# A change to a kernel

A Trainium2 kernel in Tile. Each change is traced through the code before it is run; then its result is given, and at the end why.

## The inputs

From the reference program:

~~~python
kernel_name = 'mk_gnn_ffn_d2_gnn_r32_a70c26'
~~~

The reference program's inputs, by name, type and shape:

~~~text
x: float32 [3125, 256]
src: int32 [50000]
dst: int32 [50000]
L0_gnn_W1_l: float32 [256, 256]
L0_gnn_b1: float32 [256]
L0_gnn_W1_r: float32 [256, 256]
L0_gnn_W2_l: float32 [256, 256]
L0_gnn_b2: float32 [256]
L0_gnn_W2_r: float32 [256, 256]
L0_gnn_W3: float32 [256, 256]
L0_gnn_b3: float32 [256]
L0_ffn_gate_w: float32 [256, 16]
L0_ffn_gate_b: float32 [16]
L0_ffn_w1: float32 [16, 256, 512]
L0_ffn_w2: float32 [16, 256, 512]
L0_ffn_w3: float32 [16, 512, 256]
L1_gnn_W_static: float32 [3, 64, 64]
L1_gnn_b_static: float32 [3, 64]
L1_gnn_W1: float32 [256, 128]
L1_gnn_b1: float32 [128]
L1_gnn_W2: float32 [128, 64]
L1_gnn_b2: float32 [64]
L1_gnn_W_aggr: float32 [256, 256]
L1_gnn_b_aggr: float32 [256]
L1_ffn_Wg: float32 [256, 8]
L1_ffn_bg: float32 [8]
L1_ffn_W1: float32 [8, 256, 512]
L1_ffn_b1: float32 [8, 512]
L1_ffn_W2: float32 [8, 512, 256]
L1_ffn_b2: float32 [8, 256]
~~~

## The kernel

This version passes the check below. Parts that the changes do not touch are left out, as marked.

~~~python
from contextlib import ExitStack
import concourse.bass as bass
import concourse.tile as tile
from concourse import mybir
from concourse.masks import make_identity
from concourse._compat import with_exitstack
F32 = mybir.dt.float32
F32R = mybir.dt.float32r
BF16 = mybir.dt.bfloat16
F16 = mybir.dt.float16
I32 = mybir.dt.int32
AF = mybir.ActivationFunctionType
OP = mybir.AluOpType
AX = mybir.AxisListType
P = 128
N = 3125
D = 256
E = 50000
NT = (N + P - 1) // P
NP = NT * P
LAST = N - (NT - 1) * P
PW = 512
TPP = PW // P
PANELS = [(c, min(PW, NP - c)) for c in range(0, NP, PW)]
EP = 125
NCH = E // EP
G = 4
KG = 3
CD = 64
ER = 64
NER = (E + ER - 1) // ER
KE = (NER + P - 1) // P
WN = 8
WR = 4
NW = NP // WN
UW = (N + WN - 1) // WN
NC = NW * WR // 2
NF = (N + P - 1) // P * WN
EPS = 1e-5
@with_exitstack
def kernel_body(ctx: ExitStack, tc: tile.TileContext, a, out: bass.AP):
    nc = tc.nc
    consts = ctx.enter_context(tc.tile_pool(name="consts", bufs=1))
    keep = ctx.enter_context(tc.tile_pool(name="keep", bufs=1))
    big = ctx.enter_context(tc.tile_pool(name="big", bufs=2))
    work = ctx.enter_context(tc.tile_pool(name="work", bufs=2))
    dram = ctx.enter_context(tc.tile_pool(name="dram", bufs=1, space=bass.MemoryType.DRAM))
    psum = ctx.enter_context(tc.tile_pool(name="psum", bufs=1, space=bass.MemoryType.PSUM))
    def ps_wide(name):
        return psum.tile([P, 2, PW], F32, tag="wide", name=name, bufs=2)
    def ps_one(name, shape):
        return psum.tile(shape, F32, tag="one", name=name, bufs=4)
    first_layer = ctx.enter_context(ExitStack())
    rows0 = first_layer.enter_context(tc.tile_pool(name="rows0", bufs=2))
    def load_x():
        x = rows0.tile([P, NT, D], F32, tag="rows", name="x")
        nc.vector.memset(x[:, NT - 1, :], 0.0)
        for t0 in range(0, NT - 1, 8):
            nc.sync.dma_start(
                x[:, t0 : t0 + 8, :],
                a["x"][t0 * P : (t0 + 8) * P, :].rearrange("(t p) d -> p t d", p=P),
            )
        nc.sync.dma_start(x[:LAST, NT - 1, :], a["x"][(NT - 1) * P :, :])
        return x
    x = load_x()
    ident = consts.tile([P, P], F32, name="ident")
    make_identity(nc, ident)
    eps = consts.tile([P, 1], F32, name="eps")
    nc.vector.memset(eps, EPS)
    iota = consts.tile([P, P], F32, name="iota")
    nc.gpsimd.iota(iota, pattern=[[1, P]], base=0, channel_multiplier=0, allow_small_or_imprecise_dtypes=True)
    def row_of(pool, name, n):
        t = pool.tile([P, n], F32, name=f"row_{name}")
        ap = a[name]
        nc.scalar.dma_start(t, bass.AP(tensor=ap.tensor, offset=ap.offset, ap=[[0, P], [1, n]]))
        return t
    def weight(pool, name, n):
        t = pool.tile([P, D // P, n], F32, name=f"w_{name}")
        nc.scalar.dma_start(t, a[name].rearrange("(k p) n -> p k n", p=P))
        return t
    at = dram.tile([NP + 1, NP], F32, name="at")
    deg = keep.tile([P, NT], F32, name="deg")
    NR = NP + P
    xnd0, xnd1, xb0, xb1 = (dram.tile([NR, D], F32, name=n) for n in ("xnd0", "xnd1", "xb0", "xb1"))
    behind = consts.tile([P, D], F32, name="behind")
    nc.vector.memset(behind, 0.0)
    for t in (xnd0, xnd1, xb0, xb1):
        nc.scalar.dma_start(t[NP:, :], behind)
    def build_sorted(meanwhile):
        flag = keep.tile([1, 1], I32, name="flag")
        with ExitStack() as c:
            gl = c.enter_context(tc.tile_pool(name="sl", bufs=1))
            begin = c.enter_context(ExitStack())
            gk = begin.enter_context(tc.tile_pool(name="sk", bufs=1))
            si = gk.tile([P, KE, ER], I32, name="ssi")
            di = gk.tile([P, KE, ER], I32, name="sdi")
            nc.vector.memset(si[:, KE - 1, :], 0)
            nc.vector.memset(di[:, KE - 1, :], 5 * NP)
            full, rows, rest = (KE - 1) * P * ER, (E - (KE - 1) * P * ER) // ER, E % ER
            for t, name, q in ((si, "src", nc.sync), (di, "dst", nc.scalar)):
                q.dma_start(t[:, : KE - 1, :], a[name][:full].rearrange("(k p c) -> p k c", p=P, c=ER))
                q.dma_start(t[:rows, KE - 1, :], a[name][full : E - rest].rearrange("(p c) -> p c", c=ER))
                q.dma_start(t[rows : rows + 1, KE - 1, :rest], a[name][E - rest :].rearrange("(o c) -> o c", o=1))
            def iota_of(name, shape, pattern, base=0, mult=0, dtype=F32):
                t = (gk if dtype is F32 else gl).tile(shape, dtype, name=name)
                nc.gpsimd.iota(t, pattern=pattern, base=base, channel_multiplier=mult, allow_small_or_imprecise_dtypes=True)
                return t
            start = iota_of("start", [P, NW], [[WN, NW]])
            rowof = iota_of("rowof", [P, KE], [[P, KE]], mult=1)
            win = iota_of("win", [P, NW, 2], [[1, NW], [0, 2]])
            io_key = iota_of("io_key", [P, NF, 4], [[1, NF], [0, 4]], dtype=F16)
            io_lo = iota_of("io_lo", [P, P, 4], [[1, P], [0, 4]], dtype=F16)
            io_rel = iota_of("io_rel", [P, WN, 4], [[1, WN], [0, 4]], dtype=F16)
            ones16 = gk.tile([P, P], F16, name="ones16")
            nc.vector.memset(ones16, 1.0)
            first = gk.tile([P, KE], F32, name="first")
            nc.vector.tensor_copy(first, di[:, :, 0])
            prow = ps_one("prow", [P, NW])
            for k in range(KE):
                cmp = gk.tile([P, NW], F16, name="cmp", bufs=2)
                nc.vector.tensor_scalar(cmp, start, first[:, k : k + 1], None, op0=OP.is_gt)
                nc.tensor.matmul(prow, ones16, cmp, start=(k == 0), stop=(k == KE - 1))
            row0 = gk.tile([P, NW], F32, name="row0")
            nc.vector.tensor_scalar(row0, prow, -1.0, 0.0, op0=OP.add, op1=OP.max)
            want = gk.tile([P, 2, NW, WR // 2], F32, name="want")
# ... lines 126 to 128 left out
            ti = gk.tile([P, KE, ER], I32, name="ti")
            rel_i = gk.tile([P, KE, ER], I32, name="rel_i")
            dig = [gk.tile([P, KE, ER], F16, name=f"dig{i}") for i in range(4)]
# ... lines 132 to 139 left out
            sel = big.tile([P, KE, 2, NC], F16, tag="cols", name="sel")
# ... lines 141 to 147 left out
            for i in (2, 0, 1, 3):
# ... lines 149 to 156 left out
                if i == 2:
                    off = gk.tile([P, 2, hc], F32, name="off")
# ... lines 159 to 163 left out
                t = gl.tile([P, NC], F16, name=f"got{i}")
# ... lines 165 to 171 left out
            def onehot(t, io, at_, nb):
                v = at_.rearrange("p (b c) -> p b c", c=4)
                n = io.shape[1]
                nc.vector.tensor_tensor(
                    t, io[:, None, :, :].to_broadcast([P, nb, n, 4]), v[:, :, None, :].to_broadcast([P, nb, n, 4]),
                    OP.is_equal,
                )
            ohr = big.tile([P, WR // 2, NW, WN], F16, tag="cols", name="ohr")
# ... lines 180 to 192 left out
            ones = gk.tile([P, P], F32, name="ones32")
# ... lines 194 to 196 left out
            total = gk.tile([1, 1], F32, name="total")
# ... lines 198 to 201 left out
            gw = c.enter_context(tc.tile_pool(name="sw", bufs=2))
            for t in range(NT):
                stage = gw.tile([P, NT, P], F32, name="stage")
                if t == NT - 1:
                    nc.gpsimd.memset(stage, 0.0)
                for w0 in range(t * P // WN, min((t + 1) * P // WN, UW), 4):
                    q0 = w0 * WR // 2
                    ohk = gw.tile([P, 2, NF, 4], F16, name="ohk")
                    onehot(ohk, io_key, key[:, q0 : q0 + 8], 2)
                    ohl = gw.tile([P, 2, P, 4], F16, name="ohl")
# ... lines 212 to 230 left out
    def build_graph():
        with ExitStack() as c:
            gk = c.enter_context(tc.tile_pool(name="gk", bufs=1))
            gw = c.enter_context(tc.tile_pool(name="gw", bufs=3))
            si = gk.tile([EP, NCH], I32, name="si")
            di = gk.tile([EP, NCH], I32, name="di")
# ... lines 237 to 239 left out
            zero = gk.tile([P, zw], F32, name="zero")
# ... lines 241 to 247 left out
            hi = gk.tile([EP, NCH], F32, name="hi")
            lo = gk.tile([EP, NCH], F32, name="lo")
            key = gk.tile([EP, NCH], F32, name="key")
# ... lines 251 to 257 left out
            col = gk.tile([P, P], F32, name="col")
            nc.gpsimd.iota(col, pattern=[[1, P]], base=0, channel_multiplier=-1, allow_small_or_imprecise_dtypes=True)
            before = gk.tile([P, P], F32, name="before")
            nc.vector.tensor_scalar(before, col, 0.0, None, op0=OP.is_lt)
            aside = gk.tile([P, 1], F32, name="aside")
# ... lines 263 to 265 left out
            for g in range(NCH // G):
# ... lines 267 to 274 left out
                same = gw.tile([EP, G, EP], F32, name="same")
# ... lines 276 to 281 left out
                earlier = gw.tile([EP, G, EP], F32, name="earlier")
# ... lines 283 to 285 left out
                count = gw.tile([EP, G], F32, name="count", bufs=4)
                late = gw.tile([EP, G], F32, name="late")
                nc.vector.tensor_reduce(count, same, AX.X, OP.add)
                nc.vector.tensor_reduce(late, earlier, AX.X, OP.max)
                move = gw.tile([EP, G], F32, name="move")
                nc.vector.tensor_scalar(move, kg, -1.0, aside[:EP], op0=OP.mult, op1=OP.add)
                nc.vector.tensor_mul(move, move, late)
                place = gw.tile([EP, G], I32, name="place", bufs=4)
                nc.vector.tensor_add(place, move, kg)
                for q in range(G):
                    nc.gpsimd.indirect_dma_start(
# ... lines 297 to 299 left out
                        in_offset=None,
                        compute_op=OP.add,
                    )
                oh_lo = gw.tile([EP, G, P], BF16, name="oh_lo")
# ... lines 304 to 309 left out
                oh_hi = gw.tile([EP, G, NT], BF16, name="oh_hi")
# ... lines 311 to 316 left out
                for q in range(G):
                    c_ = g * G + q
                    nc.tensor.matmul(pdeg, oh_lo[:, q, :], oh_hi[:, q, :], start=(c_ == 0), stop=(c_ == NCH - 1))
            nc.vector.tensor_copy(deg, pdeg)
    def normalize(dst, t0, n):
        mv = work.tile([P, TPP, 2], F32, name="mv")
        st = work.tile([P, TPP, 6], F32, name="st")
        for i in range(n):
            nc.vector.bn_stats(st[:, i, :], x[:, t0 + i, :])
            nc.vector.bn_aggr(mv[:, i, :], st[:, i, :])
        rstd = work.tile([P, TPP], F32, name="rstd")
        nc.scalar.activation(rstd[:, :n], mv[:, :n, 1], AF.Sqrt, bias=eps)
        nc.vector.reciprocal(rstd[:, :n], rstd[:, :n])
        for i in range(n):
            nc.vector.tensor_scalar(
                dst[:, i, :], x[:, t0 + i, :], mv[:, i, 0:1], rstd[:, i : i + 1], op0=OP.subtract, op1=OP.mult
            )
    def transpose_tile(dst, src):
        pt = ps_one("pt", [P, D // P, P])
        for k in range(D // P):
            nc.tensor.transpose(pt[:, k, :], src[:, k * P : (k + 1) * P], ident)
        nc.scalar.copy(dst, pt)
    def tiles_of(c0, w):
        return range(c0 // P, (c0 + w) // P)
    def norm_panel(xnT, c0, w, xn=None, to=None, hl=None):
        ts_ = tiles_of(c0, w)
        if xn is None:
            rows = work.tile([P, TPP, D], F32, name="rows")
        else:
            rows = xn[:, ts_[0] : ts_[-1] + 1, :]
        normalize(rows, ts_[0], len(ts_))
        for i, t in enumerate(ts_):
            transpose_tile(xnT[:, :, t * P : (t + 1) * P], rows[:, i, :])
            if hl is not None:
                split(hl, t, rows[:, i, :])
        if to is not None:
            nc.sync.dma_start(to[c0 : c0 + w, :].rearrange("(t p) d -> p t d", p=P), rows[:, : len(ts_), :])
    def product(ps, lhs, rhs, start=True, stop=True):
        for k in range(D // P):
            nc.tensor.matmul(
                ps, lhs[:, k, :], rhs[:, k, :], start=(start and k == 0), stop=(stop and k == D // P - 1)
            )
    def stream(loads, c0, w):
        for k0 in range(0, NT, KG):
            n = min(KG, NT - k0)
            blk = loads.tile([P, KG, PW], F32, tag="at", name="blk")
            nc.sync.dma_start(
                blk[:, :n, :w], at[k0 * P : (k0 + n) * P, c0 : c0 + w].rearrange("(k p) c -> p k c", p=P)
            )
            for k in range(n):
                yield k0 + k, blk[:, k, :w]
    def top2(s, n, small):
        def first_max(v, i):
            m = small.tile([P, NT], F32, name=f"m{i}")
            nc.vector.tensor_reduce(m, v, AX.X, OP.max)
            hit = small.tile([P, NT, n], F32, name=f"hit{i}")
            nc.vector.tensor_tensor(hit, v, m[:, :, None].to_broadcast([P, NT, n]), OP.is_equal)
            nc.vector.scalar_tensor_tensor(
                hit, hit, -float(P), iota[:, None, :n].to_broadcast([P, NT, n]), op0=OP.mult, op1=OP.add
            )
            at_ = small.tile([P, NT], F32, name=f"at{i}")
            nc.vector.tensor_reduce(at_, hit, AX.X, OP.min)
            nc.vector.tensor_scalar(at_, at_, float(P), None, op0=OP.add)
            oh = small.tile([P, NT, n], F32, name=f"oh{i}")
            nc.vector.tensor_tensor(
                oh,
                iota[:, None, :n].to_broadcast([P, NT, n]),
                at_[:, :, None].to_broadcast([P, NT, n]),
                OP.is_equal,
            )
            return m, oh
        m1, oh1 = first_max(s, 1)
        rest = small.tile([P, NT, n], F32, name="rest")
        nc.vector.scalar_tensor_tensor(rest, oh1, -3e38, s, op0=OP.mult, op1=OP.add)
        m2, oh2 = first_max(rest, 2)
        return m1, oh1, m2, oh2
    def scores(small, xnT, w, bias, n):
        s = small.tile([P, NT, n], F32, name="scores")
        for t in range(NT):
            pg = ps_one("pg", [P, n])
            product(pg, xnT[:, :, t * P : (t + 1) * P], w)
            nc.vector.tensor_add(s[:, t, :], pg, bias)
        return s
    def split(hl, t, row):
        nc.gpsimd.tensor_copy(hl[:, 0, t, :], row)
        nc.gpsimd.tensor_sub(hl[:, 1, t, :], row, hl[:, 0, t, :].bitcast(F32))
    xn = rows0.tile([P, 2, NT, D], F32R, tag="rows", name="xn0")
    xn0T = []
    def first_norms():
        xn0T.append(big.tile([P, D // P, NP], F32, tag="cols", name="xn0T"))
        for c0, w in PANELS:
            norm_panel(xn0T[0], c0, w, hl=xn)
    flag = build_sorted(first_norms)
    xnT = xn0T[0]
    counted = nc.values_load(flag, min_val=0, max_val=1)
    with tc.If(counted == 0):
        build_graph()
    rdeg = keep.tile([P, NT], F32, name="rdeg")
    nc.vector.tensor_scalar(rdeg, deg, 1.0, None, op0=OP.max)
    nc.vector.reciprocal(rdeg, rdeg)
    dinv = keep.tile([P, NT], F32, name="dinv")
    nc.vector.tensor_scalar(dinv, deg, 1.0, 1e-12, op0=OP.add, op1=OP.max)
    nc.scalar.activation(dinv, dinv, AF.Sqrt)
    nc.vector.reciprocal(dinv, dinv)
    def sage(loads, cw, hl, cols, wl, bl, wr, done):
        for c0, w in PANELS:
            pa = ps_wide("pa")
            for k, blk in stream(loads, c0, w):
                for m in range(D // P):
                    for i in range(2):
                        nc.tensor.matmul(
                            pa[:, m, :w], hl[:, i, k, m * P : (m + 1) * P], blk.bitcast(F32R),
                            start=(k == 0 and i == 0), stop=(k == NT - 1 and i == 1),
                        )
            agg = cw.tile([P, D // P, PW], F32, name="agg", bufs=2)
            nc.vector.tensor_copy(agg[:, 0, :w], pa[:, 0, :w])
            nc.scalar.copy(agg[:, 1, :w], pa[:, 1, :w])
            for t in tiles_of(c0, w):
                o = t * P - c0
                pr = ps_one("pr", [P, D])
                product(pr, cols[:, :, t * P : (t + 1) * P], wr)
                pl = ps_one("pl", [P, D])
                product(pl, agg[:, :, o : o + P], wl)
                h = cw.tile([P, D], F32, name="h", bufs=2)
                nc.vector.tensor_add(h, pr, bl)
                nc.vector.scalar_tensor_tensor(h, pl, rdeg[:, t : t + 1], h, op0=OP.mult, op1=OP.add)
                done(t, h)
            yield c0, w
    with ExitStack() as c:
        loads = c.enter_context(tc.tile_pool(name="loads0", bufs=3))
        cw = c.enter_context(tc.tile_pool(name="cw0", bufs=1))
        w1l, w1r = weight(cw, "L0_gnn_W1_l", D), weight(cw, "L0_gnn_W1_r", D)
        w2l, w2r, w3 = weight(cw, "L0_gnn_W2_l", D), weight(cw, "L0_gnn_W2_r", D), weight(cw, "L0_gnn_W3", D)
        b1, b2, b3 = row_of(cw, "L0_gnn_b1", D), row_of(cw, "L0_gnn_b2", D), row_of(cw, "L0_gnn_b3", D)
        h1 = rows0.tile([P, 2, NT, D], F32R, tag="rows", name="h1")
        h1T = big.tile([P, D // P, NP], F32, tag="cols", name="h1T")
        def done1(t, h):
            nc.scalar.activation(h, h, AF.Relu)
            transpose_tile(h1T[:, :, t * P : (t + 1) * P], h)
            split(h1, t, h)
        for _ in sage(loads, cw, xn, xnT, w1l, b1, w1r, done1):
            pass
        x = load_x()
        xnT = big.tile([P, D // P, NP], F32, tag="cols", name="xn1T")
        def done2(t, h):
            nc.scalar.activation(h, h, AF.Relu)
            hT = cw.tile([P, D // P, P], F32, name="hT", bufs=2)
            transpose_tile(hT, h)
            po = ps_one("po", [P, D])
            product(po, hT, w3)
            nc.vector.tensor_add(x[:, t, :], x[:, t, :], b3)
            nc.vector.tensor_add(x[:, t, :], x[:, t, :], po)
        for c0, w in sage(loads, cw, h1, h1T, w2l, b2, w2r, done2):
            norm_panel(xnT, c0, w, to=xnd0)
            ts_ = tiles_of(c0, w)
            nc.sync.dma_start(
                xb0[c0 : c0 + w, :].rearrange("(t p) d -> p t d", p=P), x[:, ts_[0] : ts_[-1] + 1, :]
            )
    first_layer.close()
    nodes = ctx.enter_context(tc.tile_pool(name="nodes", bufs=1))
    tri = consts.tile([P, P], F32, name="tri")
    nc.gpsimd.iota(tri, pattern=[[1, P]], base=0, channel_multiplier=-1, allow_small_or_imprecise_dtypes=True)
    nc.vector.tensor_scalar(tri, tri, 0.0, None, op0=OP.is_gt)
    ones = consts.tile([P, P], F32, name="ones")
    nc.vector.memset(ones, 1.0)
    pcol = consts.tile([P, 1], F32, name="pcol")
    nc.gpsimd.iota(pcol, pattern=[[1, 1]], base=0, channel_multiplier=1, allow_small_or_imprecise_dtypes=True)
    valid = consts.tile([P, 1], F32, name="valid")
    nc.vector.tensor_scalar(valid, pcol, float(LAST), None, op0=OP.is_lt)
    node1 = consts.tile([P, NT], F32, name="node1")
    nc.gpsimd.iota(node1, pattern=[[P, NT]], base=1, channel_multiplier=1, allow_small_or_imprecise_dtypes=True)
    spare = consts.tile([P, 1], F32, name="spare")
    nc.vector.tensor_scalar(spare, pcol, float(N + 1), None, op0=OP.add)
    def blocks_of(n_exp):
        return (2 * N + n_exp * (P - 1)) // P
    def route(small, ohs, gates, n_exp):
        nb = blocks_of(n_exp)
        both = small.tile([P, NT, n_exp], F32, name="both")
        for oh in ohs:
            nc.vector.tensor_scalar(oh[:, NT - 1, :], oh[:, NT - 1, :], valid, None, op0=OP.mult)
        nc.vector.tensor_add(both, ohs[0], ohs[1])
        w = NT * n_exp
        flat = both.rearrange("p t e -> p (t e)")
        pt = ps_one("prefix", [P, w])
        nc.tensor.matmul(pt, tri, flat, start=True, stop=True)
        rank = small.tile([P, NT, n_exp], F32, name="rank")
        nc.vector.tensor_copy(rank.rearrange("p t e -> p (t e)"), pt)
        pc = ps_one("totals", [P, w])
        nc.tensor.matmul(pc, ones, flat, start=True, stop=True)
        run = [small.tile([P, NT, n_exp], F32, name=f"run{i}") for i in range(2)]
        nc.vector.tensor_copy(run[0].rearrange("p t e -> p (t e)"), pc)
# ... lines 508 to 515 left out
        cnt = small.tile([P, n_exp], F32, name="cnt")
        nc.vector.tensor_scalar(cnt, run[:, NT - 1, :], float(P - 1), None, op0=OP.add)
        cnti = small.tile([P, n_exp], I32, name="cnti")
        nc.vector.tensor_copy(cnti, cnt)
        nc.vector.tensor_single_scalar(cnti, cnti, 7, op=OP.arith_shift_right)
        nblk = small.tile([P, n_exp], F32, name="nblk")
        nc.vector.tensor_copy(nblk, cnti)
        ends = [small.tile([P, n_exp], F32, name=f"ends{i}") for i in range(2)]
# ... lines 524 to 530 left out
        first = small.tile([P, n_exp], F32, name="first")
        nc.vector.tensor_sub(first, ends, nblk)
        nc.vector.tensor_scalar(first, first, float(P), None, op0=OP.mult)
        nc.vector.tensor_add(rank, rank, first[:, None, :].to_broadcast([P, NT, n_exp]))
        past = small.tile([1, nb, n_exp], F32, name="past")
# ... lines 536 to 541 left out
        exp = small.tile([1, nb], F32, name="exp")
        nc.vector.tensor_reduce(exp, past, AX.X, OP.add)
        expi = keep.tile([1, nb], I32, name=f"expi{n_exp}")
        nc.vector.tensor_scalar(expi, exp, float(n_exp - 1), None, op0=OP.min)
        pi = ps_one("rows", [P, 2, nb])
        for c, oh in enumerate(ohs):
            at_ = small.tile([P, NT, n_exp], F32, name="at_", bufs=2)
            nc.vector.tensor_mul(at_, oh, rank)
            pos = small.tile([P, NT], F32, name="pos", bufs=2)
            nc.vector.tensor_reduce(pos, at_, AX.X, OP.add)
            posi = small.tile([P, NT], I32, name="posi", bufs=2)
            nc.vector.tensor_copy(posi, pos)
            low = small.tile([P, NT], I32, name="low", bufs=2)
            nc.vector.tensor_single_scalar(low, posi, P - 1, op=OP.bitwise_and)
            nc.vector.tensor_single_scalar(posi, posi, 7, op=OP.arith_shift_right)
            lowf = small.tile([P, NT], F32, name="lowf", bufs=2)
# ... lines 558 to 561 left out
            for t in range(NT):
                row = small.tile([P, P], F32, name="row", bufs=3)
                nc.vector.tensor_scalar(row, iota, lowf[:, t : t + 1], None, op0=OP.is_equal)
                what = small.tile([P, 2, nb], F32, name="what", bufs=3)
# ... lines 566 to 580 left out
        none = small.tile([P, nb], F32, name="none")
        nc.vector.tensor_scalar(none, pi[:, 0, :], 0.0, spare, op0=OP.is_equal, op1=OP.mult)
        idx = keep.tile([P, nb], I32, name=f"idx{n_exp}")
        nc.vector.scalar_tensor_tensor(idx, none, -1.0, pi[:, 0, :], op0=OP.add, op1=OP.add)
        gate = keep.tile([P, nb], F32, name=f"gate{n_exp}")
        nc.vector.tensor_copy(gate, pi[:, 1, :])
        return idx, gate, expi
    def experts(hids, wts, xnd, xb, n_exp, idx, gate, expi, w_in, b_in, w_out, act):
        n_in, n_hid = len(w_in), w_out.shape[1] // P
        sent = []
        def begin(b):
# ... lines 592 to 596 left out
            for i, src in enumerate(w_in):
                wt = wts.tile([P, D // P, n_hid * P], F32, name=f"win{i}")
                nc.sync.dma_start(wt, src[bass.ds(e, 1)].rearrange("o (k p) n -> p (o k) n", p=P))
                win.append(wt)
            wo = wts.tile([P, n_hid, D], F32, name="wout")
            sent.append(nc.sync.dma_start(wo, w_out[bass.ds(e, 1)].rearrange("o (k p) n -> p (o k) n", p=P)))
            bi = None
            if b_in is not None:
                bi = wts.tile([P, n_hid * P], F32, name="bin")
                nc.sync.dma_start(bi, b_in[bass.ds(e, 1)].to_broadcast([P, n_hid * P]))
            xg = hids.tile([P, D], F32, name="xg", bufs=4)
# ... lines 608 to 612 left out
        def hidden(b, win, bi, xg):
            xT = hids.tile([P, D // P, P], F32, name="xT")
            transpose_tile(xT, xg)
            ph = ps_wide("ph")
            for i in range(n_in):
                for k in range(D // P):
                    nc.tensor.matmul(ph[:, i, :], xT[:, k, :], win[i][:, k, :], start=(k == 0), stop=(k == D // P - 1))
            hid = hids.tile([P, n_hid * P], F32, name="hid")
            act(hid, ph, bi)
            return hid
        def finish(b, hid, wo):
            pt = ps_one("hT", [P, n_hid, P])
            for j in range(n_hid):
                nc.tensor.transpose(pt[:, j, :], hid[:, j * P : (j + 1) * P], ident)
            hT = hids.tile([P, n_hid, P], F32, name="hTs")
            half = n_hid // 2
            nc.scalar.copy(hT[:, :half, :], pt[:, :half, :])
            nc.vector.tensor_copy(hT[:, half:, :], pt[:, half:, :])
            po = ps_one("pe", [P, D])
            for j in range(n_hid):
                nc.tensor.matmul(po, hT[:, j, :], wo[:, j, :], start=(j == 0), stop=(j == n_hid - 1))
            y = hids.tile([P, D], F32, name="y", bufs=3)
            nc.vector.tensor_scalar(y, po, gate[:, b : b + 1], None, op0=OP.mult)
            nc.gpsimd.indirect_dma_start(
                out=xb[:, :], out_offset=bass.IndirectOffsetOnAxis(ap=idx[:, b : b + 1], axis=0),
                in_=y, in_offset=None, compute_op=OP.add,
            )
        nb = blocks_of(n_exp)
        ahead = [begin(0), begin(1)]
        last = None
        for b in range(nb):
# ... lines 644 to 648 left out
            if b + 2 < nb:
                ahead.append(begin(b + 2))
        finish(*last)
    def store_panel(dst, rows, c0, w):
        nc.sync.dma_start(dst[c0 : c0 + w, :].rearrange("(t p) d -> p t d", p=P), rows)
    NE0 = 16
    xn2T = big.tile([P, D // P, NP], F32, tag="cols", name="xn2T")
    with ExitStack() as c:
        small = c.enter_context(tc.tile_pool(name="small0", bufs=1))
        cw = small
        gw0 = weight(cw, "L0_ffn_gate_w", NE0)
        gb0 = row_of(cw, "L0_ffn_gate_b", NE0)
        s = scores(small, xnT, gw0, gb0, NE0)
        red = small.tile([P, NT], F32, name="red")
        nc.vector.tensor_reduce(red, s, AX.X, OP.max)
        nc.vector.tensor_sub(s, s, red[:, :, None].to_broadcast([P, NT, NE0]))
        nc.scalar.activation(s, s, AF.Exp)
        nc.vector.tensor_reduce(red, s, AX.X, OP.add)
        nc.vector.reciprocal(red, red)
        nc.vector.tensor_mul(s, s, red[:, :, None].to_broadcast([P, NT, NE0]))
        m1, oh1, m2, oh2 = top2(s, NE0, small)
        nc.vector.tensor_add(red, m1, m2)
        nc.vector.reciprocal(red, red)
        nc.vector.tensor_mul(m1, m1, red)
        nc.vector.tensor_mul(m2, m2, red)
        idx, gate, expi = route(small, [oh1, oh2], [m1, m2], NE0)
    with ExitStack() as c:
        hids = c.enter_context(tc.tile_pool(name="hids0", bufs=2))
        wts = c.enter_context(tc.tile_pool(name="wts0", bufs=3))
        def silu_gate(hid, ph, bi):
            nc.scalar.activation(hid, ph[:, 0, :], AF.Silu)
            nc.vector.tensor_mul(hid, hid, ph[:, 1, :])
        experts(
            hids, wts, xnd0, xb0, NE0, idx, gate, expi,
            [a["L0_ffn_w1"], a["L0_ffn_w2"]], None, a["L0_ffn_w3"], silu_gate,
        )
    x = nodes.tile([P, NT, D], F32, name="x1")
    xn2 = nodes.tile([P, NT, D], F32, name="xn2")
    for c0, w in PANELS:
        ts_ = tiles_of(c0, w)
        nc.sync.dma_start(x[:, ts_[0] : ts_[-1] + 1, :], xb0[c0 : c0 + w, :].rearrange("(t p) d -> p t d", p=P))
        norm_panel(xn2T, c0, w, xn2)
    with ExitStack() as c:
        loads = c.enter_context(tc.tile_pool(name="loads1", bufs=3))
        cw = c.enter_context(tc.tile_pool(name="cw1", bufs=1))
        gp = c.enter_context(tc.tile_pool(name="gp", bufs=1))
        gw = c.enter_context(tc.tile_pool(name="gw1", bufs=2))
        ws = cw.tile([CD, 3, CD], F32, name="ws")
        nc.scalar.dma_start(ws, a["L1_gnn_W_static"].rearrange("i p q -> p i q"))
        bs = row_of(cw, "L1_gnn_b_static", 3 * CD)
        wd1 = weight(cw, "L1_gnn_W1", P)
        bd1 = cw.tile([P, 1], F32, name="bd1")
        nc.scalar.dma_start(bd1, a["L1_gnn_b1"].rearrange("(p o) -> p o", o=1))
        wd2 = cw.tile([P, CD], F32, name="wd2")
        nc.scalar.dma_start(wd2, a["L1_gnn_W2"])
        bd2 = row_of(cw, "L1_gnn_b2", CD)
        wa = weight(cw, "L1_gnn_W_aggr", D)
        ba = row_of(cw, "L1_gnn_b_aggr", D)
        g = gp.tile([P, NT, CD], F32, name="g", bufs=2)
        for t in range(NT):
            nc.vector.tensor_scalar(g[:, t, :], xn2[:, t, :CD], dinv[:, t : t + 1], None, op0=OP.mult)
        for i in range(3):
            nxt = gp.tile([P, NT, CD], F32, name="g", bufs=2)
            for c0, w in PANELS:
                pc = ps_wide("pc")
                for k, blk in stream(loads, c0, w):
                    nc.tensor.matmul(pc[:CD, 0, :w], g[:, k, :], blk, start=(k == 0), stop=False)
                for t in tiles_of(c0, w):
                    o = t * P - c0
                    nc.tensor.matmul(pc[:CD, 0, o : o + P], g[:, t, :], ident, start=False, stop=(o + P == w))
                gT = gw.tile([CD, PW], F32, tag="panel", name="gT")
                nc.scalar.copy(gT[:, :w], pc[:CD, 0, :w])
                for t in tiles_of(c0, w):
# ... lines 722 to 724 left out
                    v = gw.tile([P, CD], F32, name="v")
# ... lines 726 to 733 left out
        xnT = big.tile([P, D // P, NP], F32, tag="cols", name="xn3T")
        for c0, w in PANELS:
# ... lines 736 to 740 left out
            e1 = gw.tile([P, PW], F32, tag="panel", name="e1")
            nc.scalar.activation(e1[:, :w], pe1[:, 0, :w], AF.Gelu, bias=bd1)
            for t in tiles_of(c0, w):
                o = t * P - c0
                pd = ps_one("pd", [P, CD])
                for k0 in range(0, NT, KG * TPP):
                    n = min(KG * TPP, NT - k0)
                    row = loads.tile([P, KG, PW], F32, tag="at", name="row").rearrange("p a b -> p (a b)")
                    nc.sync.dma_start(row[:, : n * P], at[t * P : (t + 1) * P, k0 * P : (k0 + n) * P])
                    for j0 in range(k0, k0 + n, TPP):
                        js = range(j0, min(j0 + TPP, NT))
                        pb = ps_wide("pb")[:, 0, :]
                        for j in js:
                            nc.tensor.transpose(
                                pb[:, (j - j0) * P : (j - j0 + 1) * P], row[:, (j - k0) * P : (j - k0 + 1) * P], ident
                            )
                        bt = gw.tile([P, PW], F32, name="bt", bufs=3)
                        m = len(js) * P
                        if j0 // TPP % 2:
                            nc.scalar.copy(bt[:, :m], pb[:, :m])
                        else:
                            nc.vector.tensor_copy(bt[:, :m], pb[:, :m])
                        for j in js:
                            nc.tensor.matmul(
                                pd, bt[:, (j - j0) * P : (j - j0 + 1) * P], xn2[:, j, :CD],
                                start=(j == 0), stop=(j == NT - 1),
                            )
                pw = ps_one("pw", [P, CD])
                nc.tensor.matmul(pw, e1[:, o : o + P], wd2, start=True, stop=True)
                full = gw.tile([P, D], F32, name="full")
                nc.vector.tensor_add(full[:, :CD], pw, bd2)
                nc.vector.tensor_mul(full[:, :CD], full[:, :CD], pd)
                nc.vector.tensor_add(full[:, :CD], full[:, :CD], g[:, t, :])
                nc.gpsimd.tensor_copy(full[:, CD:], xn2[:, t, CD:])
                fT = gw.tile([P, D // P, P], F32, name="fT")
                transpose_tile(fT, full)
                po = ps_one("po", [P, D])
                product(po, fT, wa)
                nc.vector.tensor_add(x[:, t, :], x[:, t, :], ba)
                nc.vector.tensor_add(x[:, t, :], x[:, t, :], po)
            norm_panel(xnT, c0, w, to=xnd1)
    NE1 = 8
    with ExitStack() as c:
        small = c.enter_context(tc.tile_pool(name="small1", bufs=1))
        cw = small
        gw1 = weight(cw, "L1_ffn_Wg", NE1)
        gb1 = row_of(cw, "L1_ffn_bg", NE1)
        b2e = small.tile([NE1, D], F32, name="b2e")
        nc.scalar.dma_start(b2e, a["L1_ffn_b2"])
        s = scores(small, xnT, gw1, gb1, NE1)
        _, oh1, _, oh2 = top2(s, NE1, small)
        for t in range(NT):
            pm = ps_one("pm", [NE1, P])
            nc.tensor.matmul(pm, oh1[:, t, :], ident, start=True, stop=False)
            nc.tensor.matmul(pm, oh2[:, t, :], ident, start=False, stop=True)
            mT = work.tile([NE1, P], F32, name="mT")
            nc.scalar.copy(mT, pm)
            pb2 = ps_one("pb2", [P, D])
            nc.tensor.matmul(pb2, mT, b2e, start=True, stop=True)
            nc.vector.tensor_add(x[:, t, :], x[:, t, :], pb2)
        for c0, w in PANELS:
            ts_ = tiles_of(c0, w)
            store_panel(xb1, x[:, ts_[0] : ts_[-1] + 1, :], c0, w)
        idx, gate, expi = route(small, [oh1, oh2], None, NE1)
    with ExitStack() as c:
        hids = c.enter_context(tc.tile_pool(name="hids1", bufs=2))
        wts = c.enter_context(tc.tile_pool(name="wts1", bufs=3))
        def gelu(hid, ph, bi):
            nc.vector.tensor_add(hid, ph[:, 0, :], bi)
            nc.scalar.activation(hid, hid, AF.Gelu)
        experts(
            hids, wts, xnd1, xb1, NE1, idx, gate, expi, [a["L1_ffn_W1"]], a["L1_ffn_b1"], a["L1_ffn_W2"], gelu,
        )
    nc.sync.dma_start(out, xb1[:N, :])
_INS = [
    "x", "src", "dst",
    "L0_gnn_W1_l", "L0_gnn_b1", "L0_gnn_W1_r", "L0_gnn_W2_l", "L0_gnn_b2", "L0_gnn_W2_r", "L0_gnn_W3", "L0_gnn_b3",
    "L0_ffn_gate_w", "L0_ffn_gate_b", "L0_ffn_w1", "L0_ffn_w2", "L0_ffn_w3",
    "L1_gnn_W_static", "L1_gnn_b_static", "L1_gnn_W1", "L1_gnn_b1", "L1_gnn_W2", "L1_gnn_b2",
    "L1_gnn_W_aggr", "L1_gnn_b_aggr",
    "L1_ffn_Wg", "L1_ffn_bg", "L1_ffn_W1", "L1_ffn_b1", "L1_ffn_W2", "L1_ffn_b2",
]
def kernel(**inputs):
# ... lines 824 to 828 left out
    for name in _INS:
        v = _np.ascontiguousarray(inputs[name])
        arrays[f"in_{name}_dram"] = v
        args[name] = nc.dram_tensor(
            f"in_{name}_dram", v.shape, mybir.dt.from_np(v.dtype), kind="ExternalInput"
        ).ap()
    out = nc.dram_tensor("out_0_dram", (N, D), F32, kind="ExternalOutput").ap()
# ... lines 836 to 840 left out
~~~

## The check

Each version is built for the chip and then run in the instruction-level simulator with its race detector on. The run must end, and the outputs must be finite and agree with the reference within bounds. A version can fail by a data race, a semaphore race, a deadlock, NaN or inf, wrong values, a read of memory that it has not written, or a refusal by the build. The simulator fills memory that was never written with NaN and refuses most reads of bytes that still belong to an earlier tile. Tile gives a tile its slot at its first write; tiles of one tag take their slots in the order in which the code first writes them, while other ready work may be reordered; a deadlock over slots is found when the kernel is built.

## Change 1, to the kernel above

~~~diff
--- before.py
+++ after.py
@@ -37,6 +37,8 @@
 NC = NW * WR // 2
 NF = (N + P - 1) // P * WN
 EPS = 1e-5
+NE0 = 16
+NE1 = 8
 @with_exitstack
 def kernel_body(ctx: ExitStack, tc: tile.TileContext, a, out: bass.AP):
     nc = tc.nc
@@ -82,7 +84,7 @@
     deg = keep.tile([P, NT], F32, name="deg")
     NR = NP + P
     xnd0, xnd1, xb0, xb1 = (dram.tile([NR, D], F32, name=n) for n in ("xnd0", "xnd1", "xb0", "xb1"))
-    behind = consts.tile([P, D], F32, name="behind")
+    behind = work.tile([P, TPP, D], F32, name="rows")[:, 0, :]
     nc.vector.memset(behind, 0.0)
     for t in (xnd0, xnd1, xb0, xb1):
         nc.scalar.dma_start(t[NP:, :], behind)
@@ -318,18 +320,18 @@
                     c_ = g * G + q
                     nc.tensor.matmul(pdeg, oh_lo[:, q, :], oh_hi[:, q, :], start=(c_ == 0), stop=(c_ == NCH - 1))
             nc.vector.tensor_copy(deg, pdeg)
-    def normalize(dst, t0, n):
+    def normalize(dst, rows, n):
         mv = work.tile([P, TPP, 2], F32, name="mv")
         st = work.tile([P, TPP, 6], F32, name="st")
         for i in range(n):
-            nc.vector.bn_stats(st[:, i, :], x[:, t0 + i, :])
+            nc.vector.bn_stats(st[:, i, :], rows[:, i, :])
             nc.vector.bn_aggr(mv[:, i, :], st[:, i, :])
         rstd = work.tile([P, TPP], F32, name="rstd")
         nc.scalar.activation(rstd[:, :n], mv[:, :n, 1], AF.Sqrt, bias=eps)
         nc.vector.reciprocal(rstd[:, :n], rstd[:, :n])
         for i in range(n):
             nc.vector.tensor_scalar(
-                dst[:, i, :], x[:, t0 + i, :], mv[:, i, 0:1], rstd[:, i : i + 1], op0=OP.subtract, op1=OP.mult
+                dst[:, i, :], rows[:, i, :], mv[:, i, 0:1], rstd[:, i : i + 1], op0=OP.subtract, op1=OP.mult
             )
     def transpose_tile(dst, src):
         pt = ps_one("pt", [P, D // P, P])
@@ -338,15 +340,15 @@
         nc.scalar.copy(dst, pt)
     def tiles_of(c0, w):
         return range(c0 // P, (c0 + w) // P)
-    def norm_panel(xnT, c0, w, xn=None, to=None, hl=None):
+    def norm_panel(x, xnT, c0, w, xn=None, to=None, hl=None, base=0):
         ts_ = tiles_of(c0, w)
         if xn is None:
             rows = work.tile([P, TPP, D], F32, name="rows")
         else:
             rows = xn[:, ts_[0] : ts_[-1] + 1, :]
-        normalize(rows, ts_[0], len(ts_))
+        normalize(rows, x[:, ts_[0] - base // P : ts_[-1] + 1 - base // P, :], len(ts_))
         for i, t in enumerate(ts_):
-            transpose_tile(xnT[:, :, t * P : (t + 1) * P], rows[:, i, :])
+            transpose_tile(xnT[:, :, t * P - base : (t + 1) * P - base], rows[:, i, :])
             if hl is not None:
                 split(hl, t, rows[:, i, :])
         if to is not None:
@@ -356,10 +358,10 @@
             nc.tensor.matmul(
                 ps, lhs[:, k, :], rhs[:, k, :], start=(start and k == 0), stop=(stop and k == D // P - 1)
             )
-    def stream(loads, c0, w):
-        for k0 in range(0, NT, KG):
-            n = min(KG, NT - k0)
-            blk = loads.tile([P, KG, PW], F32, tag="at", name="blk")
+    def stream(loads, c0, w, kg=KG):
+        for k0 in range(0, NT, kg):
+            n = min(kg, NT - k0)
+            blk = loads.tile([P, kg, PW], F32, tag="at", name="blk")
             nc.sync.dma_start(
                 blk[:, :n, :w], at[k0 * P : (k0 + n) * P, c0 : c0 + w].rearrange("(k p) c -> p k c", p=P)
             )
@@ -390,13 +392,11 @@
         nc.vector.scalar_tensor_tensor(rest, oh1, -3e38, s, op0=OP.mult, op1=OP.add)
         m2, oh2 = first_max(rest, 2)
         return m1, oh1, m2, oh2
-    def scores(small, xnT, w, bias, n):
-        s = small.tile([P, NT, n], F32, name="scores")
-        for t in range(NT):
+    def scores(s, xnT, w, bias, n, tiles, base=0):
+        for t in tiles:
             pg = ps_one("pg", [P, n])
-            product(pg, xnT[:, :, t * P : (t + 1) * P], w)
+            product(pg, xnT[:, :, t * P - base : (t + 1) * P - base], w)
             nc.vector.tensor_add(s[:, t, :], pg, bias)
-        return s
     def split(hl, t, row):
         nc.gpsimd.tensor_copy(hl[:, 0, t, :], row)
         nc.gpsimd.tensor_sub(hl[:, 1, t, :], row, hl[:, 0, t, :].bitcast(F32))
@@ -405,30 +405,24 @@
     def first_norms():
         xn0T.append(big.tile([P, D // P, NP], F32, tag="cols", name="xn0T"))
         for c0, w in PANELS:
-            norm_panel(xn0T[0], c0, w, hl=xn)
+            norm_panel(x, xn0T[0], c0, w, hl=xn)
     flag = build_sorted(first_norms)
     xnT = xn0T[0]
     counted = nc.values_load(flag, min_val=0, max_val=1)
-    with tc.If(counted == 0):
-        build_graph()
     rdeg = keep.tile([P, NT], F32, name="rdeg")
-    nc.vector.tensor_scalar(rdeg, deg, 1.0, None, op0=OP.max)
-    nc.vector.reciprocal(rdeg, rdeg)
     dinv = keep.tile([P, NT], F32, name="dinv")
-    nc.vector.tensor_scalar(dinv, deg, 1.0, 1e-12, op0=OP.add, op1=OP.max)
-    nc.scalar.activation(dinv, dinv, AF.Sqrt)
-    nc.vector.reciprocal(dinv, dinv)
-    def sage(loads, cw, hl, cols, wl, bl, wr, done):
+    def sage(exact, loads, cw, hl, cols, wl, bl, wr, done):
+        one = F32 if exact else F32R
         for c0, w in PANELS:
             pa = ps_wide("pa")
-            for k, blk in stream(loads, c0, w):
+            for k, blk in stream(loads, c0, w, 2):
                 for m in range(D // P):
                     for i in range(2):
                         nc.tensor.matmul(
-                            pa[:, m, :w], hl[:, i, k, m * P : (m + 1) * P], blk.bitcast(F32R),
+                            pa[:, m, :w], hl[:, i, k, m * P : (m + 1) * P].bitcast(one), blk.bitcast(one),
                             start=(k == 0 and i == 0), stop=(k == NT - 1 and i == 1),
                         )
-            agg = cw.tile([P, D // P, PW], F32, name="agg", bufs=2)
+            agg = cw.tile([P, D // P, PW], F32, tag="agg", name="agg", bufs=2)
             nc.vector.tensor_copy(agg[:, 0, :w], pa[:, 0, :w])
             nc.scalar.copy(agg[:, 1, :w], pa[:, 1, :w])
             for t in tiles_of(c0, w):
@@ -442,36 +436,62 @@
                 nc.vector.scalar_tensor_tensor(h, pl, rdeg[:, t : t + 1], h, op0=OP.mult, op1=OP.add)
                 done(t, h)
             yield c0, w
-    with ExitStack() as c:
-        loads = c.enter_context(tc.tile_pool(name="loads0", bufs=3))
-        cw = c.enter_context(tc.tile_pool(name="cw0", bufs=1))
-        w1l, w1r = weight(cw, "L0_gnn_W1_l", D), weight(cw, "L0_gnn_W1_r", D)
-        w2l, w2r, w3 = weight(cw, "L0_gnn_W2_l", D), weight(cw, "L0_gnn_W2_r", D), weight(cw, "L0_gnn_W3", D)
-        b1, b2, b3 = row_of(cw, "L0_gnn_b1", D), row_of(cw, "L0_gnn_b2", D), row_of(cw, "L0_gnn_b3", D)
-        h1 = rows0.tile([P, 2, NT, D], F32R, tag="rows", name="h1")
-        h1T = big.tile([P, D // P, NP], F32, tag="cols", name="h1T")
-        def done1(t, h):
-            nc.scalar.activation(h, h, AF.Relu)
-            transpose_tile(h1T[:, :, t * P : (t + 1) * P], h)
-            split(h1, t, h)
-        for _ in sage(loads, cw, xn, xnT, w1l, b1, w1r, done1):
-            pass
-        x = load_x()
-        xnT = big.tile([P, D // P, NP], F32, tag="cols", name="xn1T")
-        def done2(t, h):
-            nc.scalar.activation(h, h, AF.Relu)
-            hT = cw.tile([P, D // P, P], F32, name="hT", bufs=2)
-            transpose_tile(hT, h)
-            po = ps_one("po", [P, D])
-            product(po, hT, w3)
-            nc.vector.tensor_add(x[:, t, :], x[:, t, :], b3)
-            nc.vector.tensor_add(x[:, t, :], x[:, t, :], po)
-        for c0, w in sage(loads, cw, h1, h1T, w2l, b2, w2r, done2):
-            norm_panel(xnT, c0, w, to=xnd0)
-            ts_ = tiles_of(c0, w)
-            nc.sync.dma_start(
-                xb0[c0 : c0 + w, :].rearrange("(t p) d -> p t d", p=P), x[:, ts_[0] : ts_[-1] + 1, :]
-            )
+    scores0 = keep.tile([P, NT, NE0], F32, name="scores0")
+    h1 = rows0.tile([P, 2, NT, D], F32R, tag="rows", name="h1")
+    h1T = big.tile([P, D // P, NP], F32, tag="cols", name="h1T")
+    def first_graph(exact):
+        nc.vector.tensor_scalar(rdeg, deg, 1.0, None, op0=OP.max)
+        nc.vector.reciprocal(rdeg, rdeg)
+        nc.vector.tensor_scalar(dinv, deg, 1.0, 1e-12, op0=OP.add, op1=OP.max)
+        nc.scalar.activation(dinv, dinv, AF.Sqrt)
+        nc.vector.reciprocal(dinv, dinv)
+        with ExitStack() as c:
+            loads = c.enter_context(tc.tile_pool(name="loads0", bufs=3))
+            cw = c.enter_context(tc.tile_pool(name="cw0", bufs=1))
+            xp = c.enter_context(tc.tile_pool(name="xp", bufs=1))
+            w1l, w1r = weight(cw, "L0_gnn_W1_l", D), weight(cw, "L0_gnn_W1_r", D)
+            w2l, w2r, w3 = weight(cw, "L0_gnn_W2_l", D), weight(cw, "L0_gnn_W2_r", D), weight(cw, "L0_gnn_W3", D)
+            b1, b2, b3 = row_of(cw, "L0_gnn_b1", D), row_of(cw, "L0_gnn_b2", D), row_of(cw, "L0_gnn_b3", D)
+            def done1(t, h):
+                nc.scalar.activation(h, h, AF.Relu)
+                transpose_tile(h1T[:, :, t * P : (t + 1) * P], h)
+                split(h1, t, h)
+            for _ in sage(exact, loads, cw, xn, xnT, w1l, b1, w1r, done1):
+                pass
+            gw0 = weight(cw, "L0_ffn_gate_w", NE0)
+            gb0 = row_of(cw, "L0_ffn_gate_b", NE0)
+            def done2(t, h):
+                nc.scalar.activation(h, h, AF.Relu)
+                hT = cw.tile([P, D // P, P], F32, name="hT")
+                transpose_tile(hT, h)
+                po = ps_one("po", [P, D])
+                product(po, hT, w3)
+                i = t % TPP
+                if i == 0:
+                    x.append(xp.tile([P, TPP, D], F32, name="xp"))
+                    n, m = min(TPP, NT - t), min(TPP, NT - 1 - t)
+                    if m < n:
+                        nc.vector.memset(x[-1][:, m, :], 0.0)
+                        nc.sync.dma_start(x[-1][:LAST, m, :], a["x"][(NT - 1) * P :, :])
+                    if m:
+                        nc.sync.dma_start(
+                            x[-1][:, :m, :], a["x"][t * P : (t + m) * P, :].rearrange("(t p) d -> p t d", p=P)
+                        )
+                nc.vector.tensor_add(x[-1][:, i, :], x[-1][:, i, :], b3)
+                nc.vector.tensor_add(x[-1][:, i, :], x[-1][:, i, :], po)
+            x = []
+            for c0, w in sage(exact, loads, cw, h1, h1T, w2l, b2, w2r, done2):
+                pT = cw.tile([P, D // P, PW], F32, tag="agg", name="pT", bufs=2)
+                norm_panel(x[-1], pT, c0, w, to=xnd0, base=c0)
+                scores(scores0, pT, gw0, gb0, NE0, tiles_of(c0, w), c0)
+                nc.sync.dma_start(
+                    xb0[c0 : c0 + w, :].rearrange("(t p) d -> p t d", p=P), x[-1][:, : w // P, :]
+                )
+    with tc.If(counted == 0) as if_sorted:
+        build_graph()
+        first_graph(exact=True)
+    with if_sorted.Else():
+        first_graph(exact=False)
     first_layer.close()
     nodes = ctx.enter_context(tc.tile_pool(name="nodes", bufs=1))
     tri = consts.tile([P, P], F32, name="tri")
@@ -651,14 +671,10 @@
         finish(*last)
     def store_panel(dst, rows, c0, w):
         nc.sync.dma_start(dst[c0 : c0 + w, :].rearrange("(t p) d -> p t d", p=P), rows)
-    NE0 = 16
     xn2T = big.tile([P, D // P, NP], F32, tag="cols", name="xn2T")
     with ExitStack() as c:
         small = c.enter_context(tc.tile_pool(name="small0", bufs=1))
-        cw = small
-        gw0 = weight(cw, "L0_ffn_gate_w", NE0)
-        gb0 = row_of(cw, "L0_ffn_gate_b", NE0)
-        s = scores(small, xnT, gw0, gb0, NE0)
+        s = scores0
         red = small.tile([P, NT], F32, name="red")
         nc.vector.tensor_reduce(red, s, AX.X, OP.max)
         nc.vector.tensor_sub(s, s, red[:, :, None].to_broadcast([P, NT, NE0]))
@@ -687,7 +703,7 @@
     for c0, w in PANELS:
         ts_ = tiles_of(c0, w)
         nc.sync.dma_start(x[:, ts_[0] : ts_[-1] + 1, :], xb0[c0 : c0 + w, :].rearrange("(t p) d -> p t d", p=P))
-        norm_panel(xn2T, c0, w, xn2)
+        norm_panel(x, xn2T, c0, w, xn2)
     with ExitStack() as c:
         loads = c.enter_context(tc.tile_pool(name="loads1", bufs=3))
         cw = c.enter_context(tc.tile_pool(name="cw1", bufs=1))
@@ -778,8 +794,7 @@
                 product(po, fT, wa)
                 nc.vector.tensor_add(x[:, t, :], x[:, t, :], ba)
                 nc.vector.tensor_add(x[:, t, :], x[:, t, :], po)
-            norm_panel(xnT, c0, w, to=xnd1)
-    NE1 = 8
+            norm_panel(x, xnT, c0, w, to=xnd1)
     with ExitStack() as c:
         small = c.enter_context(tc.tile_pool(name="small1", bufs=1))
         cw = small
@@ -787,7 +802,8 @@
         gb1 = row_of(cw, "L1_ffn_bg", NE1)
         b2e = small.tile([NE1, D], F32, name="b2e")
         nc.scalar.dma_start(b2e, a["L1_ffn_b2"])
-        s = scores(small, xnT, gw1, gb1, NE1)
+        s = small.tile([P, NT, NE1], F32, name="scores")
+        scores(s, xnT, gw1, gb1, NE1, range(NT))
         _, oh1, _, oh2 = top2(s, NE1, small)
         for t in range(NT):
             pm = ps_one("pm", [NE1, P])
~~~

### Trace

**1. The hunks.**
- `NE0`, `NE1` move to module level.
- `behind` becomes slice 0 of a `work` tile, tag `rows`.
- `normalize` takes `rows`; `norm_panel` takes `x` and `base`; `stream` takes `kg`; `scores` takes `s`, `tiles`, `base`.
- The arithmetic of `rdeg` and `dinv` moves into `first_graph`; their tiles stay outside.
- `sage` streams with `kg=2`, bitcasts both operands to `one`, and names tag `agg`.
- `scores0`, `h1`, `h1T` are declared outside; `first_graph` adds pool `xp`, `pT` on tag `agg`, `hT` with one slot, and a local list `x`.
- `first_graph` is traced in `tc.If` (`exact=True`) and in `Else` (`exact=False`).
- `s = scores0`; later callers take the new signatures.

**2. `behind`.** The memset writes `[:, 0, :]` and the four DMAs read only that slice. The third `rows` tile of `work` (panel 1 of `first_norms`) reuses the slot after the release, which depends on those DMAs, and they wait only on the memset.

**3. Names.** `x = []` makes `x` local to `first_graph`, and `done2` first runs after it. `first_norms` still sees the outer `x`. `xn3T` rebinds the outer `xnT` only after both traces of `first_graph`.

**4. Indices of the second `sage`.** NT = 25, NP = 3200, LAST = 53. Panels start at 0, 512, …, 2560 with w = 512, and at 3072 with w = 128.
- t = 0: n = 4, m = 4, DMA of rows 0..511.
- t = 20: n = 4, m = min(4, 4) = 4, rows 2560..3071.
- t = 24: n = 1, m = 0. The memset covers `[:, 0, :]`, the DMA fills 53 rows, and `if m:` is skipped.

`norm_panel` with base = 3072 reads `x[:, 0:1]` and writes `pT` columns 0..127. `scores` reads the same columns, and `xb0` takes `[:, :1, :]`. With base = 512 the slices are 0:4 and columns 0..511. No unwritten slice of `xp` or `pT` is read.

**5. `stream` with kg = 2.** k0 = 0, 2, …, 24, and the last trip has n = 1. k still runs 0..24, so `start` and `stop` fall as before. `pa[:, 0]` and `pa[:, 1]` are 2 KiB each, separate banks. The Trainium skill, "PSUM — Partial Sum Buffer", states that a starting matmul clears the written-bits of its own bank only, so the two groups stay independent.

**6. Operands.** With `exact=True` both operands are F32; with `exact=False` both are F32R. Slice 0 plus slice 1 of `hl` reproduces the row, since `split` subtracts slice 0. Was `blk` written as the type read? It is an F32 tile filled by DMA, and the exact arm reads it as such. Whether tiles declared F32R may be read as F32 the Trainium skill does not say; it is a 4-byte view at the same aligned address, as `split` uses.

**7. Slots inside an arm.**
- Tag `agg`, two slots, write order agg0, pT0, agg1, pT1. agg1 can take the slot of agg0 (last read: `pl` of panel 0); pT1 can take the slot of pT0 (last read: `scores` of panel 0). Both readers come earlier in the code.
- `xp`, one slot: panel 1's DMA waits for the `xb0` store and `normalize` of panel 0, neither of which needs panel 1.
- `hT`, one slot: read by `product(po, hT, w3)` directly after its write.
- Tag `one`, four slots: `pr`, `pl`, `pt`, `po`, `pg` are each drained by the next lines.

No cycle arises here.

**8. Slots across the branch.** `h1` and `h1T` are declared outside but first written in `done1`, inside the arms. Is a slot free there?
- `rows0` holds `x` and `xn0`. `h1` needs the slot of `x`, whose readers are all in `first_norms`, ahead of the `If`.
- `big`, tag `cols`: `sel`, `ohr` and `xn0T` come first. `xn0T` is read in the arm, so `h1T` needs the slot of `ohr`. Its readers are in `build_sorted`, partly left out, and the whole function is traced before the `If`.
- `xn2T` then waits for `xn0T`, last read in the arms; `xn3T` waits for `h1T`. Removing `xn1T` shortens the chain.

Each outer tile has one address for both arms, and the slot it needs is free before either arm begins.

**9. Writers before readers.** Both arms write all of `rdeg`, `dinv`, `scores0[:, 0..24, :]`, `xnd0[:NP]` and `xb0[:NP]`. In the `If` arm `build_graph()` writes `deg` ahead of the `rdeg` line. In `Else`, `deg` and `at` must come from `build_sorted`; those lines are left out. The removed block took with it the second `load_x`, `xn1T` and their waits; nothing reads either now. The `Sqrt` on ScalarE waits on the VectorE write of `dinv` through the tile dependency, and the memset then DMA on `xp` is ordered the same way.

**10. SBUF per partition during `first_graph`.**
- `rows0`: 2 × 51200 = 102400. `big`: 2 × 25600 = 51200. `sel` is 7·2·800·2 = 22400 and `ohr` is 12800, so `xnT` sets the size.
- `work`: `rows` 8192, `mv` 64, `st` 192, `rstd` 64 padded; `mT` 1024 belongs to the same pool.
- `consts`: `ident`, `iota`, `tri`, `ones` 2048, small tiles about 230.
- `keep`: `scores0` 1600, `deg`/`rdeg`/`dinv` 384. nb = (6250 + 2032)//128 = 64 and (6250 + 1016)//128 = 56 give 768 + 672.
- `loads0`: 3 × 4096 = 12288.
- `cw0`: weights 10240, rows 3072, `gw0` 128, `gb0` 64, `agg` 8192, `h` 2048, `hT` 1024, total 24768.
- `xp`: 4096.

The sum is 102400 + 51200 + 9536 + 2278 + 3424 + 12288 + 24768 + 4096 = 209990. The Trainium skill, "SBUF — State Buffer", gives about 208 KiB usable. Against the passing version: `loads0` −6144, `behind` −1024, `hT` −1024, `xp` +4096, `scores0` +1600, gate +192, net −2304. This phase shrinks.

**11. Other phases.** `scores0` adds 1600 bytes for the whole kernel and `behind` returns 1024, net +576. The code of `build_sorted` and `build_graph` has left-out lines, so that total cannot be formed from the print. The pools of `build_graph` close before `loads0` opens.

**12. Values.** The residual is x + b3 + po per tile, from the same input rows. Gate scores use the same normalized transposed rows, per panel. The softmax works in place on `scores0`, which only `top2` reads afterwards. Layer 1 calls keep base = 0.

**13. Forecast.** No printed line gives a certain fault. The possible ones rank as follows: a build refusal for 576 more bytes in the sorting phase or for the F32 view of an F32R tile; then a slot problem for `h1` and `h1T`, first written inside two arms. The riskiest new access is the first write of `h1T` in `done1`. It is closed by `flag = build_sorted(first_norms)`, which places every reader of the earlier `cols` and `rows` tiles it displaces ahead of `tc.If`. The version is expected to pass.

Verdict before the run: it passes the check (chance of passing: 66 in 100).

### Result

The version passed the check. It also gave the right result on a Trainium2 chip.

## Why change 1 passed

A near version deadlocked:

~~~text
DeadlockException: Deadlock detected!
Tile x_7523 (needed by I-7524, InstMemset from kernel.py::59) is waiting for a slot of tag 'rows' of pool 'rows0' (bufs=2); all of that tag's slots are held by h1_6267, xn0_102.
Tile pa_8298 (needed by I-8301, InstMatmult from kernel.py::421) is waiting for a slot of tag 'wide' of pool 'psum' (bufs=2); all of that tag's slots are held by pa_7788, pa_8043.
Tile blk_8341 (needed by I-8342, InstDMACopy from kernel.py::365) is waiting for a slot of tag 'at' of pool 'loads0' (bufs=3); all of that tag's slots are held by blk_8299, blk_8313, blk_8327.
[cut]
~~~

From that version to this one (the hunks that bear on the fault; 9 others are left out):

~~~diff
--- before.py
+++ after.py
@@ -438,6 +438,7 @@
             yield c0, w
     scores0 = keep.tile([P, NT, NE0], F32, name="scores0")
+    h1 = rows0.tile([P, 2, NT, D], F32R, tag="rows", name="h1")
+    h1T = big.tile([P, D // P, NP], F32, tag="cols", name="h1T")
     def first_graph(exact):
-        nonlocal x
         nc.vector.tensor_scalar(rdeg, deg, 1.0, None, op0=OP.max)
         nc.vector.reciprocal(rdeg, rdeg)
@@ -448,9 +449,8 @@
             loads = c.enter_context(tc.tile_pool(name="loads0", bufs=3))
             cw = c.enter_context(tc.tile_pool(name="cw0", bufs=1))
+            xp = c.enter_context(tc.tile_pool(name="xp", bufs=1))
             w1l, w1r = weight(cw, "L0_gnn_W1_l", D), weight(cw, "L0_gnn_W1_r", D)
             w2l, w2r, w3 = weight(cw, "L0_gnn_W2_l", D), weight(cw, "L0_gnn_W2_r", D), weight(cw, "L0_gnn_W3", D)
             b1, b2, b3 = row_of(cw, "L0_gnn_b1", D), row_of(cw, "L0_gnn_b2", D), row_of(cw, "L0_gnn_b3", D)
-            h1 = rows0.tile([P, 2, NT, D], F32R, tag="rows", name="h1")
-            h1T = big.tile([P, D // P, NP], F32, tag="cols", name="h1T")
             def done1(t, h):
                 nc.scalar.activation(h, h, AF.Relu)
@@ -459,5 +459,4 @@
             for _ in sage(exact, loads, cw, xn, xnT, w1l, b1, w1r, done1):
                 pass
-            x = load_x()
             gw0 = weight(cw, "L0_ffn_gate_w", NE0)
             gb0 = row_of(cw, "L0_ffn_gate_b", NE0)
@@ -468,13 +467,24 @@
                 po = ps_one("po", [P, D])
                 product(po, hT, w3)
-                nc.vector.tensor_add(x[:, t, :], x[:, t, :], b3)
-                nc.vector.tensor_add(x[:, t, :], x[:, t, :], po)
+                i = t % TPP
+                if i == 0:
+                    x.append(xp.tile([P, TPP, D], F32, name="xp"))
+                    n, m = min(TPP, NT - t), min(TPP, NT - 1 - t)
+                    if m < n:
+                        nc.vector.memset(x[-1][:, m, :], 0.0)
+                        nc.sync.dma_start(x[-1][:LAST, m, :], a["x"][(NT - 1) * P :, :])
+                    if m:
+                        nc.sync.dma_start(
+                            x[-1][:, :m, :], a["x"][t * P : (t + m) * P, :].rearrange("(t p) d -> p t d", p=P)
+                        )
+                nc.vector.tensor_add(x[-1][:, i, :], x[-1][:, i, :], b3)
+                nc.vector.tensor_add(x[-1][:, i, :], x[-1][:, i, :], po)
+            x = []
             for c0, w in sage(exact, loads, cw, h1, h1T, w2l, b2, w2r, done2):
                 pT = cw.tile([P, D // P, PW], F32, tag="agg", name="pT", bufs=2)
-                norm_panel(pT, c0, w, to=xnd0, base=c0)
+                norm_panel(x[-1], pT, c0, w, to=xnd0, base=c0)
                 scores(scores0, pT, gw0, gb0, NE0, tiles_of(c0, w), c0)
-                ts_ = tiles_of(c0, w)
                 nc.sync.dma_start(
-                    xb0[c0 : c0 + w, :].rearrange("(t p) d -> p t d", p=P), x[:, ts_[0] : ts_[-1] + 1, :]
+                    xb0[c0 : c0 + w, :].rearrange("(t p) d -> p t d", p=P), x[-1][:, : w // P, :]
                 )
     with tc.If(counted == 0) as if_sorted:
~~~

The tightest resource is tag `rows` of `rows0`, with two slots. During `first_graph`, `xn0` holds one and `h1` holds the other.

The near version ran `x = load_x()` inside `first_graph`, a third tile of that tag. The message names it: x_7523, needed by the memset I-7524, waits while h1_6267 and xn0_102 hold both slots. `h1` cannot leave, because the second `sage` reads it on every panel and `done2` needs `x` from the first panel. The `pa` and `blk` waits likely follow from that stall.

The same `load_x()` stood in the original passing kernel. There the first `sage` was the last reader of `xn0`, so its slot freed in time. Now `xn0` is read in both arms.

The deciding rule comes from the message: `xn0` keeps its slot at that point. The likely reason is that a tile written outside and read in both arms is released only after its readers in both. The message does not name the arm.

The passing version holds through `x.append(xp.tile([P, TPP, D], F32, name="xp"))`. The residual rows come per panel from a pool opened inside the arm. Only `h1` still needs a `rows` slot, and it takes the one `x` frees after `first_norms`. Moving `h1` and `h1T` outside on its own: not run.

The trace in hindsight. Steps 7 and 8 decided it: `xp` has no cycle, and `h1` takes the slot of `x`. The listed terms add up to 209990 and −2304, but step 10 leaves out `flag` of `keep`, 4 bytes before padding, which the margin to about 208 KiB covers.

The trace missed the sharpest risk. Step 9 noted the removal of the second `load_x` without seeing that it avoids a third `rows` tile, and step 13 ranked `h1T` as riskiest.

Step 8's order of `sel`, `ohr`, `xn0T`, step 9's `deg` and `at` in `Else`, and step 11 rested on left-out lines.

The build settles the 576 extra bytes, the F32 view of F32R tiles, and the slots of `h1` and `h1T`. Which arm the runs took is not shown.

To carry over. When code moves into both arms of `tc.If` and `Else`, count each tag's slots with outer tiles read in both arms as held for the whole branch. Then check that every tile of that tag first written inside an arm still finds a free slot.
